# Zero-fills on the GpSimd queue between the row gathers of layers 0, 2 and 3, with their scratch view and semaphore

A Trainium2 kernel in raw Bass, reviewed for correctness before it was run.

## The reference

~~~python
import numpy as np
import jax
import jax.numpy as jnp
def _softmax(x, axis=-1):
    return jax.nn.softmax(x, axis=axis)
def _gelu(x):
    return jax.nn.gelu(x, approximate=True)
def _silu(x):
    return jax.nn.silu(x)
def _sigmoid(x):
    return jax.nn.sigmoid(x)
def _layernorm(x, axis=-1, eps=1e-05):
    m = jnp.mean(x, axis=axis, keepdims=True)
    v = jnp.var(x, axis=axis, keepdims=True)
    return (x - m) / jnp.sqrt(v + eps)
def _scatter_add(tgt, idx, src, axis=0):
    return tgt.at[idx].add(src)
def _segment_sum(src, seg, n):
    return jax.ops.segment_sum(src, seg, n)
kernel_name = 'mk_gnn_preln_d4_gnn_r8_3b8757'
def setup_inputs(seed: int=0):
    np.random.seed(seed)
    _w = jnp.asarray
    def _rec_inputs():
        import jax
        import jax.numpy as jnp
        _gk = jax.random.key(seed)
        x = -0.0005121 + 1.001 * jax.random.normal(jax.random.fold_in(_gk, 1), (12500, 32), jnp.float32)
        src = jax.random.randint(jax.random.fold_in(_gk, 2), (400000,), 0, 12500, jnp.int32)
        dst = jax.random.randint(jax.random.fold_in(_gk, 3), (400000,), 0, 12500, jnp.int32)
        _o = jnp.argsort(dst, stable=True)
        src = src[_o]
        dst = dst[_o]
        edge_attr_3 = 0.000549083 + 1.00031 * jax.random.normal(jax.random.fold_in(_gk, 12), (400000, 3), jnp.float32)
        edge_attr_32 = jax.random.uniform(jax.random.fold_in(_gk, 13), (400000, 32), jnp.float32, 0.0, 1)
        edge_attr_5 = -0.000325185 + 1.00005 * jax.random.normal(jax.random.fold_in(_gk, 14), (400000, 5), jnp.float32)
        edge_weight1 = 0.000452788 + 0.999756 * jax.random.normal(jax.random.fold_in(_gk, 16), (400000, 1), jnp.float32)
        return (x, src, dst, edge_attr_3, edge_attr_32, edge_attr_5, edge_weight1)
    x, src, dst, edge_attr_3, edge_attr_32, edge_attr_5, edge_weight1 = _rec_inputs()
    def _L0_gnn_setup():
        import jax, jax.numpy as jnp
        import numpy as np
        N_NODES = 12500
        N_EDGES = 200000
        D_FEAT = 32
        key = jax.random.key(seed)
        k1, k2, k3, k4 = jax.random.split(key, 4)
        rel = jax.random.normal(k1, (N_NODES, D_FEAT), dtype=jnp.float32)
        pattern = jax.random.uniform(k2, (N_EDGES, D_FEAT), dtype=jnp.float32)
        src = jax.random.randint(k3, (N_EDGES,), 0, N_NODES, dtype=jnp.int64)
        dst = jax.random.randint(k4, (N_EDGES,), 0, N_NODES, dtype=jnp.int64)
        return {'rel': rel, 'pattern': pattern, 'src': src, 'dst': dst}
    _L0_gnn_all = _L0_gnn_setup()
    _L0_gnn_in = {k: v for k, v in _L0_gnn_all.items() if k in ()}
    del _L0_gnn_all
    def _L1_gnn_setup():
        import jax, jax.numpy as jnp
        import numpy as np
        N = 12500
        E = 200000
        D = 32
        key = jax.random.key(seed)
        k_x, k_e, kq, kk, kv, ko = jax.random.split(key, 6)
        s = 1.0 / np.sqrt(D).astype(np.float32)
        x = jax.random.normal(k_x, (N, D), dtype=jnp.float32)
        edge_index = jax.random.randint(k_e, (2, E), 0, N, dtype=jnp.int64)
        Wq = jax.random.normal(kq, (D, D), dtype=jnp.float32) * s
        Wk = jax.random.normal(kk, (D, D), dtype=jnp.float32) * s
        Wv = jax.random.normal(kv, (D, D), dtype=jnp.float32) * s
        Wo = jax.random.normal(ko, (D, D), dtype=jnp.float32) * s
        return {'x': x, 'edge_index': edge_index, 'Wq': Wq, 'Wk': Wk, 'Wv': Wv, 'Wo': Wo}
    _L1_gnn_all = _L1_gnn_setup()
    _L1_gnn_in = {k: v for k, v in _L1_gnn_all.items() if k in ('Wq', 'Wk', 'Wv', 'Wo')}
    del _L1_gnn_all
    def _L2_gnn_setup():
        import jax, jax.numpy as jnp
        import numpy as np
        import math
        N_NODES = 12500
        N_EDGES = 200000
        IN_DIM = 32
        OUT_DIM = 32
        key = jax.random.key(seed)
        k1, k2, k3, k4 = jax.random.split(key, 4)
        X = jax.random.normal(k1, (N_NODES, IN_DIM), dtype=jnp.float32)
        src_idx = jax.random.randint(k2, (N_EDGES,), 0, N_NODES, dtype=jnp.int64)
        dst_idx = jax.random.randint(k3, (N_EDGES,), 0, N_NODES, dtype=jnp.int64)
        stdv = 1.0 / math.sqrt(OUT_DIM)
        W = jax.random.uniform(k4, (IN_DIM, OUT_DIM), dtype=jnp.float32, minval=-stdv, maxval=stdv)
        return {'X': X, 'W': W, 'src_idx': src_idx, 'dst_idx': dst_idx}
    _L2_gnn_all = _L2_gnn_setup()
    _L2_gnn_in = {k: v for k, v in _L2_gnn_all.items() if k in ('W',)}
    del _L2_gnn_all
    def _L3_gnn_setup():
        import jax, jax.numpy as jnp
        import numpy as np
        import math
        M = 8
        COMBOS = [(0, 0, 0), (0, 1, 1), (1, 0, 1), (1, 1, 0), (1, 1, 1), (2, 1, 1)]
        def _cg_coeff(j1, m1, j2, m2, j3, m3):
            if m3 != m1 + m2:
                return 0.0
            f = math.factorial
            vmin = max(0, j2 - j3 - m1, j1 + m2 - j3)
            vmax = min(j1 + j2 - j3, j1 - m1, j2 + m2)
            pref = (2 * j3 + 1) * f(j3 + j1 - j2) * f(j3 - j1 + j2) * f(j1 + j2 - j3) / f(j1 + j2 + j3 + 1)
            pref *= f(j3 + m3) * f(j3 - m3) * f(j1 - m1) * f(j1 + m1) * f(j2 - m2) * f(j2 + m2)
            s = 0.0
            for v in range(vmin, vmax + 1):
                s += (-1) ** v / (f(v) * f(j1 + j2 - j3 - v) * f(j1 - m1 - v) * f(j2 + m2 - v) * f(j3 - j2 + m1 + v) * f(j3 - j1 - m2 + v))
            return math.sqrt(pref) * s
        def _su2_cg(l1, l2, l3):
            C = np.zeros((2 * l1 + 1, 2 * l2 + 1, 2 * l3 + 1), dtype=np.complex128)
            for m1 in range(-l1, l1 + 1):
                for m2 in range(-l2, l2 + 1):
                    m3 = m1 + m2
                    if -l3 <= m3 <= l3:
                        C[m1 + l1, m2 + l2, m3 + l3] = _cg_coeff(l1, m1, l2, m2, l3, m3)
            return C
        def _qmat(l):
            q = np.zeros((2 * l + 1, 2 * l + 1), dtype=np.complex128)
            for m in range(-l, 0):
                q[l + m, l + abs(m)] = 1 / np.sqrt(2)
                q[l + m, l - abs(m)] = -1j / np.sqrt(2)
            q[l, l] = 1.0
            for m in range(1, l + 1):
                q[l + m, l + abs(m)] = (-1) ** m / np.sqrt(2)
                q[l + m, l - abs(m)] = 1j * (-1) ** m / np.sqrt(2)
            return (-1j) ** l * q
        def _so3_cg(l1, l2, l3):
            C = np.einsum('ij,kl,mn,ikn->jlm', _qmat(l1), _qmat(l2), np.conj(_qmat(l3)).T, _su2_cg(l1, l2, l3))
            assert np.abs(C.imag).max() < 1e-06
            C = C.real
            return C / np.linalg.norm(C)
        CG = {c: jnp.asarray(_so3_cg(*c), dtype=jnp.float32) for c in COMBOS}
        N, E = (12500, 200000)
        ks = jax.random.split(jax.random.key(seed), 6)
        return {'node_irreps': jax.random.normal(ks[0], (N, 4 * M), jnp.float32), 'edge_index': jax.random.randint(ks[1], (2, E), 0, N, dtype=jnp.int32), 'sh0': jax.random.normal(ks[2], (E, 1), jnp.float32), 'sh1': jax.random.normal(ks[3], (E, 3), jnp.float32), 'sh2': jax.random.normal(ks[4], (E, 5), jnp.float32), 'W': jax.random.normal(ks[5], (len(COMBOS), M, M), jnp.float32)}
    _L3_gnn_all = _L3_gnn_setup()
    _L3_gnn_in = {k: v for k, v in _L3_gnn_all.items() if k in ('W',)}
    del _L3_gnn_all
    return {'x': x, 'src': src, 'dst': dst, 'edge_attr_3': edge_attr_3, 'edge_attr_32': edge_attr_32, 'edge_attr_5': edge_attr_5, 'edge_weight1': edge_weight1, 'L1_gnn_Wq': _L1_gnn_in['Wq'], 'L1_gnn_Wk': _L1_gnn_in['Wk'], 'L1_gnn_Wv': _L1_gnn_in['Wv'], 'L1_gnn_Wo': _L1_gnn_in['Wo'], 'L2_gnn_W': _L2_gnn_in['W'], 'L3_gnn_W': _L3_gnn_in['W']}
def reference(x, src, dst, edge_attr_3, edge_attr_32, edge_attr_5, edge_weight1, L1_gnn_Wq, L1_gnn_Wk, L1_gnn_Wv, L1_gnn_Wo, L2_gnn_W, L3_gnn_W):
    import jax
    import jax.numpy as jnp
    def _L0_gnn_ref(rel, pattern, src, dst):
        import jax, jax.numpy as jnp
        import numpy as np
        N_NODES = 12500
        N_EDGES = 200000
        D_FEAT = 32
        msg = rel[src] * pattern
        sums = jax.ops.segment_sum(msg, dst, num_segments=N_NODES)
        deg = jax.ops.segment_sum(jnp.ones((msg.shape[0],), msg.dtype), dst, num_segments=N_NODES)
        h_N = sums / jnp.maximum(deg, 1.0)[:, None]
        return h_N + rel
    def _L1_gnn_ref(x, edge_index, Wq, Wk, Wv, Wo):
        import jax, jax.numpy as jnp
        import numpy as np
        N = 12500
        E = 200000
        D = 32
        sender, receiver = (edge_index[0], edge_index[1])
        n = x.shape[0]
        scale = x.shape[1] ** (-0.5)
        Q = x @ Wq
        K = x @ Wk
        V = x @ Wv
        scores = jnp.sum(Q[receiver] * K[sender], axis=1) * scale
        smax = jax.ops.segment_max(scores, receiver, num_segments=n)
        alpha = jnp.exp(scores - smax[receiver])
        Z = jax.ops.segment_sum(alpha, receiver, num_segments=n)
        alpha = alpha / (Z[receiver] + 1e-06)
        out = jax.ops.segment_sum(alpha[:, None] * V[sender], receiver, num_segments=n)
        return x + out @ Wo
    def _L2_gnn_ref(X, W, src_idx, dst_idx):
        import jax, jax.numpy as jnp
        import numpy as np
        import math
        N_NODES = 12500
        N_EDGES = 200000
        IN_DIM = 32
        OUT_DIM = 32
        agg = jax.ops.segment_sum(X[src_idx], dst_idx, num_segments=N_NODES)
        return agg @ W
    def _L3_gnn_ref(node_irreps, edge_index, sh0, sh1, sh2, W):
        import jax, jax.numpy as jnp
        import numpy as np
        import math
        M = 8
        COMBOS = [(0, 0, 0), (0, 1, 1), (1, 0, 1), (1, 1, 0), (1, 1, 1), (2, 1, 1)]
        def _cg_coeff(j1, m1, j2, m2, j3, m3):
            if m3 != m1 + m2:
                return 0.0
            f = math.factorial
            vmin = max(0, j2 - j3 - m1, j1 + m2 - j3)
            vmax = min(j1 + j2 - j3, j1 - m1, j2 + m2)
            pref = (2 * j3 + 1) * f(j3 + j1 - j2) * f(j3 - j1 + j2) * f(j1 + j2 - j3) / f(j1 + j2 + j3 + 1)
            pref *= f(j3 + m3) * f(j3 - m3) * f(j1 - m1) * f(j1 + m1) * f(j2 - m2) * f(j2 + m2)
            s = 0.0
            for v in range(vmin, vmax + 1):
                s += (-1) ** v / (f(v) * f(j1 + j2 - j3 - v) * f(j1 - m1 - v) * f(j2 + m2 - v) * f(j3 - j2 + m1 + v) * f(j3 - j1 - m2 + v))
            return math.sqrt(pref) * s
        def _su2_cg(l1, l2, l3):
            C = np.zeros((2 * l1 + 1, 2 * l2 + 1, 2 * l3 + 1), dtype=np.complex128)
            for m1 in range(-l1, l1 + 1):
                for m2 in range(-l2, l2 + 1):
                    m3 = m1 + m2
                    if -l3 <= m3 <= l3:
                        C[m1 + l1, m2 + l2, m3 + l3] = _cg_coeff(l1, m1, l2, m2, l3, m3)
            return C
        def _qmat(l):
            q = np.zeros((2 * l + 1, 2 * l + 1), dtype=np.complex128)
            for m in range(-l, 0):
                q[l + m, l + abs(m)] = 1 / np.sqrt(2)
                q[l + m, l - abs(m)] = -1j / np.sqrt(2)
            q[l, l] = 1.0
            for m in range(1, l + 1):
                q[l + m, l + abs(m)] = (-1) ** m / np.sqrt(2)
                q[l + m, l - abs(m)] = 1j * (-1) ** m / np.sqrt(2)
            return (-1j) ** l * q
        def _so3_cg(l1, l2, l3):
            C = np.einsum('ij,kl,mn,ikn->jlm', _qmat(l1), _qmat(l2), np.conj(_qmat(l3)).T, _su2_cg(l1, l2, l3))
            assert np.abs(C.imag).max() < 1e-06
            C = C.real
            return C / np.linalg.norm(C)
        CG = {c: jnp.asarray(_so3_cg(*c), dtype=jnp.float32) for c in COMBOS}
        N, E = (node_irreps.shape[0], edge_index.shape[1])
        src = node_irreps[edge_index[0]]
        feats = {0: src[:, :M][:, :, None], 1: src[:, M:].reshape(E, M, 3)}
        sh = {0: sh0, 1: sh1, 2: sh2}
        msg = {0: jnp.zeros((E, M, 1), node_irreps.dtype), 1: jnp.zeros((E, M, 3), node_irreps.dtype)}
        for idx, (le, ln, lo) in enumerate(COMBOS):
            base = jnp.einsum('ijk,ei,emj->emk', CG[le, ln, lo], sh[le], feats[ln])
            msg[lo] = msg[lo] + jnp.einsum('io,eik->eok', W[idx], base)
        tgt = edge_index[1]
        agg0 = jax.ops.segment_sum(msg[0].reshape(E, M), tgt, num_segments=N)
        agg1 = jax.ops.segment_sum(msg[1].reshape(E, 3 * M), tgt, num_segments=N)
        return jnp.concatenate([agg0, agg1], axis=1)
    edge_index = jnp.stack([src, dst])
    h = jnp.maximum(_layernorm(x, axis=-1), 0.0)
    x = x + _L0_gnn_ref(h, edge_attr_32, src, dst)
    h = jnp.maximum(_layernorm(x, axis=-1), 0.0)
    x = x + _L1_gnn_ref(h, edge_index, L1_gnn_Wq, L1_gnn_Wk, L1_gnn_Wv, L1_gnn_Wo)
    h = jnp.maximum(_layernorm(x, axis=-1), 0.0)
    x = x + _L2_gnn_ref(h, L2_gnn_W, src, dst)
    h = jnp.maximum(_layernorm(x, axis=-1), 0.0)
    x = x + _L3_gnn_ref(h, edge_index, edge_weight1, edge_attr_3, edge_attr_5, L3_gnn_W)
    return x
_drawn_inputs = setup_inputs
def setup_inputs(seed=0):
    import zlib
    import numpy as np
    out = dict(_drawn_inputs(seed))
    spreads = {}
    factors = {'edge_attr_32': 4.846, 'L1_gnn_Wk': 3.029}
    for name, (base, spread) in spreads.items():
        noise = np.random.default_rng([zlib.crc32(name.encode()), seed]).standard_normal(out[name].shape)
        drawn = base * np.exp(spread * noise) if base else spread * noise
        out[name] = jnp.asarray(drawn.astype(out[name].dtype))
    for name, factor in factors.items():
        out[name] = (out[name] * factor).astype(out[name].dtype)
    return out
~~~

## The kernel before

This version passed the check below.

Parts that the change does not touch are left out, as marked.

~~~python
from contextlib import ExitStack
import math
import numpy as np
import concourse.bass as bass
from concourse import mybir
F32 = mybir.dt.float32
I32 = mybir.dt.int32
I16 = mybir.dt.int16
BF16 = mybir.dt.bfloat16
F32R = mybir.dt.float32r
ALU = mybir.AluOpType
ACT = mybir.ActivationFunctionType
AX_X = mybir.AxisListType.X
P = 128
D = 32
G = 4
J = 25
CH = D * J
RING = 5
LAYERS = 4
PT = 14
SH = 9
BIG = 1.0e30
H0 = 14
PE_COLS = ((6,) * RING, (4,) * RING, (6,) * RING, (2,) * RING)
PE_MAX = max(max(c) for c in PE_COLS)
BIT_BUFS = (3, 2, 3, 2)
TILE_BUFS = (3, 4, 3, 2)
LN_EPS = 1.0e-5
Z_EPS = 1.0e-6
START = 1
HALF = CH // 2
M_COL, Z_COL = D, D + D // 2
LAYER3_TERMS = [(0, 0), (0, 1)] + [(c, i) for c in (1, 2, 3) for i in (2, 3, 4)] + [(c, 5) for c in range(4, 9)]
def gnn_kernel(nc, x_in, src_c, src_pe, dst_c, dst_w, pattern_c, sh_c, wq, wk, wv, wo, w2, w3,
               c_ones, c_tri, c_group, c_iota, c_half, c_sel, c_expand, c_coupling, c_target, out):
    KT = x_in.shape[1]
    NCH = src_c.shape[0]
    TURNS = NCH // RING
    PIECES = KT // PT
    N_PAD = KT * P
    GE = NCH * CH
    E = G * GE
    PC = PT * D
    H1 = KT // H0
    KEYS = PE_MAX * (NCH + 2)
    assert NCH % RING == 0 and KT % PT == 0 and all(sum(PE_COLS[l]) % b[l] == 0 for l in range(LAYERS) for b in (TILE_BUFS, BIT_BUFS))
    assert all(len(set(PE_COLS[l])) == 1 and PE_COLS[l][0] % TILE_BUFS[l] == 0 for l in range(LAYERS))
    h_table = nc.dram_tensor("h_table", [N_PAD, D], F32, kind="Internal").ap()
    q_table = nc.dram_tensor("q_table", [N_PAD, D], F32, kind="Internal").ap()
    q_edges = nc.dram_tensor("q_edges", [E + N_PAD, D], F32, kind="Internal").ap()
    key_rows = nc.dram_tensor("key_rows", [NCH + 2, PE_MAX * P], I16, kind="Internal").ap()
    sums = nc.dram_tensor("sums", [E, D], F32, kind="Internal").ap()
    attn = nc.dram_tensor("attn", [E, 2 * D], F32, kind="Internal").ap()
    q_chunks = q_edges[0:E, :].rearrange("(c p j) f -> c p (j f)", p=P, j=J)
    sums_chunks = sums.rearrange("(c p j) f -> c p (j f)", p=P, j=J)
    attn_chunks = attn.rearrange("(c p j) f -> c p (j f)", p=P, j=J)
    with ExitStack() as ctx:
        def sb(name, shape, dt=F32):
            return ctx.enter_context(nc.sbuf_tensor(name, shape, dt))
        def sem(name):
            return ctx.enter_context(nc.semaphore(name))
        def sems(name, n=RING):
            return [sem(f"{name}{r}") for r in range(n)]
        xs = sb("xs", [P, KT, D])
        end_row = sb("end_row", [P, KT], I32)
        begin_row = sb("begin_row", [P, KT], I32)
        part_mask = sb("part_mask", [P, 4, KT])
        part_mean = sb("part_mean", [P, 4, KT])
        counts = sb("counts", [P, KT])
        border = sb("border", [P, 3, 2 * D])
        ln = sb("ln", [P, 4, PT])
        aw = sb("aw", [P, 6, PT])
        idx = sb("idx", [P, RING, J], I32)
        first_idx = sb("first_idx", [G, 1], I32)
        first_q = sb("first_q", [G, D])
        rows = sb("rows", [P, RING, CH])
        edge_in = sb("edge_in", [P, RING, CH])
        dwin = sb("dwin", [P, RING, CH + 1], I32)
        outs = sb("outs", [P, RING, 2 * CH])
        node_rows = outs[:, :, :].rearrange("p r c -> p (r c)")
        h_parts = sb("h_parts", [P, 2, KT * D], F32R)
        keys = sb("keys", [P, RING, PE_MAX * P], I16)
        h0_of = sb("h0_of", [P, KEYS], I16)
        h0_mask = sb("h0_mask", [P, PE_MAX, H0])
        tile_rows = sb("tile_rows", [P, H0 * D])
        target = sb("target", [P, H1, 2], I16)
        one_hots = [sb(f"one_hot{b}", [P, H1, P], F32R) for b in range(max(TILE_BUFS))]
        bit_hots = [sb(f"bit_hot{b}", [P, H1, P], BF16)[:, :, :] for b in range(2)]
        work = sb("work", [P, 14, CH])
        (hT, qT, keep, qh, prod, u, d, Z, ph, O, mz_m, mz, nb, s_sb) = (work[:, k, :] for k in range(14))
        one_hot_lo = work[:, 5:7, :].rearrange("p a c -> p (a c)").bitcast(BF16).rearrange("p (j n) -> p j n", n=P)
        one_hot_hi = work[:, 7:9, :].rearrange("p a c -> p (a c)").bitcast(BF16)[:, 0:J * KT]\
            .rearrange("p (j n) -> p j n", n=KT)
        node_work = work[:, 10:14, :].rearrange("p a c -> p (a c)")[:, 0:6 * PC].rearrange("p (a c) -> p a c", c=PC)
        h_new, nT, nt = node_work[:, 0:2, :], node_work[:, 2:4, :], node_work[:, 4:6, :]
        mx = sb("mx", [P, CH + 1])
        carry = sb("carry", [P, 4])
        sh_parts, shT = u[:, 0:CH // 2].bitcast(BF16), u[:, CH // 2:CH].bitcast(BF16)
        sh_rest = d[:, 0:J * SH].rearrange("p (j c) -> p j c", c=SH)
        rise = qT
        weighted = [qT, qh, prod]
        bit_hots.append(nb[:, 0:H1 * P // 2].bitcast(BF16).rearrange("p (h n) -> p h n", n=P))
        spare = work[:, 13, 6 * PC - 3 * CH:CH]
        dst_t = spare[:, 0:RING * J].bitcast(I32).rearrange("p (r j) -> p r j", j=J)
        dst_parts = spare[:, RING * J:RING * J + 2 * J].bitcast(I32).rearrange("p (a j) -> p a j", j=J)
        dst_pairs = spare[:, RING * J + 2 * J:RING * J + 4 * J].bitcast(I16).rearrange("p (a j b) -> p a j b", j=J, b=2)
        part_bias = hT[:, 0:4 * KT].rearrange("p (a k) -> p a k", k=KT)
        ones, tri = mx[:, 0:P], mx[:, P:2 * P]
        group_ones = sb("group_ones", [P, P])
        iota = sb("iota", [P, P], I16)
        half = sb("half", [P, 3])
        sel = sb("sel", [P, SH, P], BF16)
        staged = [0]
        def stage(parts, *shape):
            n = int(np.prod(shape))
            at, staged[0] = staged[0], staged[0] + n
            flat = node_rows[0:parts, at:at + n]
            return flat if len(shape) == 1 else flat.rearrange("p (a b) -> p a b", b=shape[1])
        sel_f = stage(P, SH * P)
        expand = stage(8, P)
        coupling = stage(P, len(LAYER3_TERMS), D)
        eps = sb("eps", [P, 1])
        w_in = stage(D, 4, D)
        w_t = stage(D, 3, D)
        w_t_wide = stage(D, 2, P)
        w3_in = stage(8, 6, 8)
        w3_wide = stage(8, 6, D)
        w3_full = stage(P, 6, D)
        t_sum = stage(P, SH, D)
        t_tmp = stage(P, D)
        early = work[:, 2:10, :].rearrange("p a c -> p (a c)")[:, 0:6 * KEYS].rearrange("p (a k) -> p a k", a=3)
        src_i, src_f = [early[:, k, :].bitcast(I32) for k in (0, 1)], [early[:, k, :] for k in (2, 1)]
        key_i16 = stage(P, -(-KEYS // 2)).bitcast(I16)[:, 0:KEYS]
        bd_q = sb("bd_q", [P, P])
        bd_vo = sb("bd_vo", [P, P])
        bd_w2 = sb("bd_w2", [P, P])
        bd_t = sb("bd_t", [P, SH, P])
        banks = [ctx.enter_context(nc.psum_tensor(f"bank{b}", [P, 512], F32)) for b in range(6)]
        bcast = banks[0:3]
        tile_banks = banks[3:6] + banks[0:2]
        node_ps = banks[5]
        acc = ctx.enter_context(nc.psum_tensor("acc", [P, 2, 512], F32))
        consts_loaded, weights_loaded, x_loaded = sem("consts_loaded"), sem("weights_loaded"), sem("x_loaded")
        zeros_ready, q_zeroed = sem("zeros_ready"), sem("q_zeroed")
        idx_loaded, dwin_loaded, edge_loaded = sems("idx_loaded"), sems("dwin_loaded"), sems("edge_loaded")
        dst_loaded = sems("dst_loaded")
        rows_gathered = [sems(f"rows_gathered{a}_") for a in range(2)]
        chunk_begun = sem("chunk_begun")
        parts_ready, keys_ready, keys_stored, keys_loaded = sem("parts_ready"), sem("keys_ready"), sem("keys_stored"), sems("keys_loaded")
        one_hot_made, one_hot_cast, tile_ready, tile_used, picked = sem("one_hot_made"), sem("one_hot_cast"), sem("tile_ready"), sem("tile_used"), sem("picked")
        rows_used, edge_used, keep_ready = sems("rows_used"), sems("edge_used"), sems("keep_ready")
        outs_ready, outs_stored = sems("outs_ready"), sems("outs_stored")
        one_hot_ready, counts_ready, counts_added = sem("one_hot_ready"), sem("counts_ready"), sem("counts_added")
        prod_ready, score_ready, score_copied, nb_ready = sem("prod_ready"), sem("score_ready"), sem("score_copied"), sem("nb_ready")
        decay_in, decay_ready, p_in, p_ready = sem("decay_in"), sem("decay_ready"), sem("p_in"), sem("p_ready")
        mx_ready, rise_ready, mz_m_ready = sem("mx_ready"), sem("rise_ready"), sem("mz_m_ready")
        shT_ready = sem("shT_ready")
        bcast_ready, weighted_ready, weighted_used = sems("bcast_ready", 3), sems("weighted_ready", 3), sems("weighted_used", 3)
        msg_copied = sem("msg_copied")
        mask_made = sem("mask_made")
        step = sem("step")
        h_ready, h_stored = sem("h_ready"), sems("h_stored", 2)
        q_ready, q_stored, q_scattered = sem("q_ready"), sem("q_stored"), sem("q_scattered")
        first_loaded, first_gathered, first_stored = sem("first_loaded"), sem("first_gathered"), sem("first_stored")
        node_index_ready, node_gathered = sem("node_index_ready"), sems("node_gathered", PIECES)
        border_loaded = sem("border_loaded")
        prep_lhs, prep_ps = sem("prep_lhs"), sem("prep_ps")
        var_ready, std_ready = sem("var_ready"), sem("std_ready")
        part_in, part_exp = sem("part_in"), sem("part_exp")
        mix_in, mix_ps, mix_out = sem("mix_in"), sem("mix_ps"), sem("mix_out")
        x_ready, x_stored = sem("x_ready"), sem("x_stored")
        block = ctx.enter_context(nc.Block())
        def use(l, t, more=0):
            return t + (l * TURNS + 1 + more)
        def gathers(l, t, r):
            each = 16 * (J - PE_COLS[l][r])
            return t * each + (each + (16 * TURNS * (J - PE_COLS[l - 2][r]) if l >= 2 else 0))
        per_turn = [sum(c) for c in PE_COLS]
        tile_base = [sum(TURNS * per_turn[k] + PE_COLS[k][0] for k in range(l)) for l in range(LAYERS + 1)]
        def first_tile(l, chunk):
            return chunk // RING * per_turn[l] + sum(PE_COLS[l][0:chunk % RING])
        def tiles(l, chunk, which):
            return [first_tile(l, chunk) + q for q in which if q < PE_COLS[l][chunk % RING]]
        def place(l, i):
            chunk = max(c for c in range(3 * RING) if first_tile(l, c) <= i)
            return chunk, i - first_tile(l, chunk)
        one_hot_base = [tile_base[l] + sum(TILE_BUFS[0:l]) for l in range(LAYERS + 1)]
        def tile_no(base, l, t, i):
            return base[l] + i if t is None else t * per_turn[l] + (base[l] + i)
        def keys_use(l, t, chunk):
            n = l * (TURNS + (1 if chunk % RING < 2 else 0)) + chunk // RING + 1
            return n if t is None else t + n
        def chunk_no(l, t, r, more=0):
            return t * RING + (l * NCH + r + 1 + more)
        @block.sync
        def _(sp):
            sp.dma_start(xs[:, :, :], x_in).then_inc(x_loaded, 16)
            sp.dma_start(src_i[0], src_pe).then_inc(consts_loaded, 16)
            for tile, const in ((ones, c_ones), (tri, c_tri), (group_ones, c_group), (iota, c_iota), (half, c_half),
                                (expand, c_expand)):
                sp.dma_start(tile[:, :], const).then_inc(consts_loaded, 16)
            sp.dma_start(sel_f, c_sel).then_inc(consts_loaded, 16)
            sp.dma_start(coupling[:, :, :], c_coupling).then_inc(consts_loaded, 16)
            sp.dma_start(target[:, :, :], c_target).then_inc(consts_loaded, 16)
            for n, w in enumerate((wq, wk, wv, wo)):
                sp.dma_start(w_in[:, n, :], w).then_inc(weights_loaded, 16)
            sp.dma_start(w3_in[:, :, :], w3.rearrange("n i o -> i n o")).then_inc(weights_loaded, 16)
            sp.wait_ge(zeros_ready, 1)
            for g in range(G):
                sp.dma_start(bd_w2[D * g:D * g + D, D * g:D * g + D], w2).then_inc(weights_loaded, 16)
            sp.dma_start(first_idx[:, :], dst_c[0, 0:P:D, 0:1], allow_slow_non_contiguous=True).then_inc(first_loaded, 16)
            def store_h(n):
                q = n % PIECES
                sp.wait_ge(h_ready, n + 1)
                sp.dma_start(h_table[q * PT * P:(q + 1) * PT * P, :].rearrange("(k p) f -> p k f", p=P),
                             h_new[:, n % 2, :].rearrange("p (k f) -> p k f", f=D)).then_inc(h_stored[n % 2], 16)
            for q in range(PIECES):
                store_h(q)
            sp.wait_ge(keys_ready, 1)
            sp.dma_start(key_rows.rearrange("c k -> (c k)").rearrange("(p n) -> p n", p=P), key_i16).then_inc(keys_stored, 16)
            def load_keys(l, t, chunk):
                n = PE_COLS[l][chunk % RING] * P
                c = bass.ds(chunk if t is None else t * RING + chunk, 1)
                sp.dma_start(keys[:, chunk % RING, 0:n], key_rows[c, PE_MAX * P - n:PE_MAX * P].broadcast_to([P, n]))\
                    .then_inc(keys_loaded[chunk % RING], 16)
            for l in range(LAYERS):
                if l == 0:
                    sp.wait_ge(keys_stored, 16)
                else:
                    sp.wait_ge(one_hot_made, one_hot_base[l] + START)
                load_keys(l, None, 0)
                load_keys(l, None, 1)
                with sp.Fori(0, TURNS) as t:
                    for r in range(RING):
                        c = bass.ds(t * RING + r, 1)
                        sp.wait_ge(rows_used[r], use(l, t, START - 1))
                        sp.dma_start(idx[:, r, :], src_c[c].rearrange("o p j -> (o p) j")).then_inc(idx_loaded[r], 16)
                        sp.wait_ge(keep_ready[r], use(l, t, START - 1))
                        for g in range(G):
                            sp.dma_start(dwin[D * g:D * g + D, r, :],
                                         dst_w[c, g, :].broadcast_to([D, CH + 1])).then_inc(dwin_loaded[r], 16)
                        if l == 0:
                            sp.dma_start(edge_in[:, r, :], pattern_c[c].rearrange("o p c -> (o p) c")).then_inc(edge_loaded[r], 16)
                            sp.wait_ge(one_hot_ready, t * RING + START)
                            sp.dma_start(dst_t[:, r, :], dst_c[c].rearrange("o p j -> (o p) j")).then_inc(dst_loaded[r], 16)
                        if l == 1:
                            sp.wait_ge(first_stored, 16)
                            sp.wait_ge(edge_used[r], t + START)
                            sp.dma_start(edge_in[:, r, :], q_chunks[c].rearrange("o p c -> (o p) c")).then_inc(edge_loaded[r], 16)
                        if l == 3:
                            sp.wait_ge(edge_used[r], t + (TURNS + START))
                            sp.dma_start(edge_in[:, r, 0:J * SH], sh_c[c].rearrange("o p c -> (o p) c")).then_inc(edge_loaded[r], 16)
                        sp.wait_ge(one_hot_made, tile_no(one_hot_base, l, t, first_tile(l, max(r - 2, 0)) + START))
                        load_keys(l, t, r + 2)
                if l == 3:
                    sp.wait_ge(edge_used[0], 2 * TURNS + START)
                    sp.dma_start(edge_in[:, 0, 0:J * SH], sh_c[NCH]).then_inc(edge_loaded[0], 16)
                for r in range(RING):
                    sp.wait_ge(outs_stored[r], 16 * (l + 1) * TURNS + START)
                if l == 1:
                    last = attn_chunks[NCH - 1:NCH, D - 1:3 * D:D, (J - 1) * 2 * D:J * 2 * D]
                    sp.dma_start(border[:, :, :], last.broadcast_to([P, 3, 2 * D])).then_inc(border_loaded, 16)
                else:
                    last = sums_chunks[NCH - 1:NCH, D - 1:3 * D:D, (J - 1) * D:J * D]
                    sp.dma_start(border[:, :, 0:D], last.broadcast_to([P, 3, D])).then_inc(border_loaded, 16)
                for q in range(PIECES):
                    if l < LAYERS - 1:
                        store_h((l + 1) * PIECES + q)
                    if l == 0:
                        sp.wait_ge(q_ready, q + 1)
                        sp.dma_start(q_table[q * PT * P:(q + 1) * PT * P, :].rearrange("(k p) f -> p k f", p=P),
                                     node_rows[:, q * PC:(q + 1) * PC].rearrange("p (k f) -> p k f", f=D)).then_inc(q_stored, 16)
                    if l == LAYERS - 1:
                        sp.wait_ge(x_ready, q + 1)
                        sp.dma_start(out[:, q * PT:(q + 1) * PT, :], xs[:, q * PT:(q + 1) * PT, :]).then_inc(x_stored, 16)
            sp.wait_ge(x_stored, 16 * PIECES)
        @block.gpsimd
        def _(pool):
            for l in range(LAYERS):
                if l == 1:
                    pool.wait_ge(q_zeroed, 16 * TURNS)
                    for q in range(PIECES):
                        pool.wait_ge(q_ready, q + 1)
                        for k in range(q * PT, (q + 1) * PT):
                            nc.gpsimd.indirect_dma_start(
                                out=q_edges[:, :], out_offset=bass.IndirectOffsetOnAxis(ap=begin_row[:, k:k + 1], axis=0),
                                in_=node_rows[:, k * D:(k + 1) * D], in_offset=None).then_inc(q_scattered, 16)
                    pool.wait_ge(first_loaded, 16)
                    pool.wait_ge(q_stored, 16 * PIECES)
                    nc.gpsimd.indirect_dma_start(
                        out=first_q[:, :], out_offset=None, in_=q_table[:, :],
                        in_offset=bass.IndirectOffsetOnAxis(ap=first_idx[:, :], axis=0)).then_inc(first_gathered, 16)
                    pool.wait_ge(first_gathered, 16)
                    pool.wait_ge(q_scattered, 16 * KT)
                    pool.dma_start(q_chunks[0, 0:P:D, 0:D], first_q[:, :]).then_inc(first_stored, 16)
                for a in range(2):
                    pool.wait_ge(h_stored[a], 16 * ((PIECES * (l + 1) + 1 - a) // 2))
                with pool.Fori(0, TURNS) as t:
                    for r in range(RING):
                        pool.wait_ge(rows_used[r], use(l, t, START - 1))
                        pool.wait_ge(idx_loaded[r], use(l, t) * 16)
                        pool.sem_inc(chunk_begun, 1)
                        for j in range(J - PE_COLS[l][r]):
                            nc.gpsimd.indirect_dma_start(
                                out=rows[:, r, j * D:(j + 1) * D], out_offset=None, in_=h_table[:, :],
                                in_offset=bass.IndirectOffsetOnAxis(ap=idx[:, r, j:j + 1], axis=0)).then_inc(rows_gathered[l % 2][r], 16)
                if l == 0:
                    pool.wait_ge(node_index_ready, 1)
                for r in range(RING):
                    pool.wait_ge(outs_stored[r], 16 * (l + 1) * TURNS + START)
                table, width = (attn, 2 * D) if l == 1 else (sums, D)
                for k in range(KT):
                    nc.gpsimd.indirect_dma_start(
                        out=node_rows[:, k * width:(k + 1) * width], out_offset=None, in_=table[:, :],
                        in_offset=bass.IndirectOffsetOnAxis(ap=end_row[:, k:k + 1], axis=0)).then_inc(node_gathered[k // PT], 16)
        @block.scalar
        def _(act):
            for s in (*outs_stored, score_copied, msg_copied):
                act.sem_inc(s, START)
            def std(n):
                act.wait_ge(var_ready, n + 1)
                nc.scalar.activation(ln[:, 2, :], ln[:, 1, :], ACT.Sqrt, bias=eps[:, :], scale=1.0 / D).then_inc(std_ready, 1)
            def mix_copy(n, scale):
                act.wait_ge(mix_ps, n + 1)
                nc.scalar.activation(nT[:, 1, :], node_ps[:, 0:PC], ACT.Copy, scale=scale).then_inc(mix_out, 1)
            def store(l, t, r, chunks, width):
                act.wait_ge(outs_ready[r], use(l, t))
                act.dma_start(chunks[bass.ds(t * RING + r, 1)].rearrange("o p c -> (o p) c"),
                              outs[:, r, 0:width]).then_inc(outs_stored[r], 16)
            def cast_one_hot(l, t, i):
                act.wait_ge(one_hot_made, tile_no(one_hot_base, l, t, i + 1 + START))
                nc.scalar.activation(one_hots[i % TILE_BUFS[l]][:, :, :], bit_hots[i % BIT_BUFS[l]], ACT.Copy).then_inc(one_hot_cast, 1)
            def cast_first(l):
                for i in range(PE_COLS[l][0] + TILE_BUFS[l]):
                    cast_one_hot(l, None, i)
            def cast_next(l, t, r, which):
                for i in tiles(l, r + 1, which):
                    cast_one_hot(l, t, i + TILE_BUFS[l])
            for q in range(PIECES):
                std(q)
            act.wait_ge(zeros_ready, 1)
            cast_first(0)
            with act.Fori(0, TURNS) as t:
                act.dma_start(q_edges[bass.ds(t * (RING * P * J), RING * P * J), :].rearrange("(p r a) f -> p r (a f)", p=P, r=RING),
                              qT.unsqueeze(1).broadcast_to([P, RING, CH])).then_inc(q_zeroed, 16)
                for r in range(RING):
                    cast_next(0, t, r, range(PE_MAX))
                    store(0, t, r, sums_chunks, CH)
            for q in range(PIECES):
                std(PIECES + q)
                mix_copy(q, float(D) ** -0.5)
            cast_first(1)
            with act.Fori(0, TURNS) as t:
                for r in range(RING):
                    n = chunk_no(0, t, r)
                    act.wait_ge(keep_ready[r], use(1, t, START))
                    nc.scalar.activation(nb, keep, ACT.Copy, scale=BIG, bias=-BIG).then_inc(nb_ready, 1)
                    act.wait_ge(score_ready, n)
                    nc.scalar.activation(s_sb.rearrange("p (a c) -> p a c", a=2), acc[:, :, 0:HALF], ACT.Copy).then_inc(score_copied, 1)
                    cast_next(1, t, r, range(2))
                    act.wait_ge(rise_ready, n)
                    nc.scalar.activation(d, rise, ACT.Relu, scale=-1.0).then_inc(p_in, 1)
                    nc.scalar.activation(u, rise, ACT.Relu).then_inc(decay_in, 1)
                    act.wait_ge(p_in, n)
                    nc.scalar.activation(d, d, ACT.Exp, scale=-1.0).then_inc(p_ready, 1)
                    act.wait_ge(decay_in, n)
                    nc.scalar.activation(u, u, ACT.Exp, scale=-1.0).then_inc(decay_ready, 1)
                    nc.scalar.activation(mz_m, mx[:, 1:CH + 1], ACT.Copy, scale=half[:, 0:1]).then_inc(mz_m_ready, 1)
                    cast_next(1, t, r, range(2, PE_MAX))
                    store(1, t, r, attn_chunks, 2 * CH)
            for q in range(PIECES):
                act.wait_ge(part_in, q + 1)
                nc.scalar.activation(aw[:, 0:4, :], aw[:, 0:4, :], ACT.Exp).then_inc(part_exp, 1)
                mix_copy(PIECES + q, 1.0)
                std(2 * PIECES + q)
            cast_first(2)
            with act.Fori(0, TURNS) as t:
                for r in range(RING):
# ... lines 380 to 392 left out
        def _(pe):
            for s in weighted_used:
                pe.sem_inc(s, START)
            pe.wait_ge(prep_lhs, 1)
            nc.tensor.matmul(acc[:, 0, 0:D], w_t_wide[:, 0, :], w_t[:, 1, :], start=True, stop=True)
# ... lines 398 to 401 left out
            def gather_tile(l, c, i):
# ... lines 403 to 406 left out
                for h1 in range(H1):
                    for part in range(2):
                        last = nc.tensor.matmul(tile_banks[b][:, 0:H0 * D], one_hots[b][:, h1, :],
                                                h_parts[:, part, h1 * H0 * D:(h1 + 1) * H0 * D],
                                                start=(h1 == 0 and part == 0), stop=(h1 == H1 - 1 and part == 1))
                last.then_inc(tile_ready, 1)
            def gather_first(l):
                pe.wait_ge(parts_ready, PIECES * (l + 1))
# ... lines 415 to 420 left out
            gather_first(0)
            with pe.Fori(0, NCH) as c:
                gather_next(0, c, range(2))
                pe.wait_ge(one_hot_ready, c + (1 + START))
                pe.wait_ge(counts_added, c + START)
                for j in range(J):
                    last = nc.tensor.matmul(acc[:, 0, 0:KT], one_hot_lo[:, j, :], one_hot_hi[:, j, :],
                                            start=(j == 0), stop=(j == J - 1))
                last.then_inc(counts_ready, 1)
                gather_next(0, c, range(2, PE_COLS[0][0]))
            pe.wait_ge(counts_added, NCH + START)
            nc.tensor.matmul(acc[:, 0, 0:KT], tri[:, :], counts[:, :], start=True, stop=True)
            nc.tensor.matmul(acc[:, 1, 0:KT], ones, counts[:, :], start=True, stop=True).then_inc(prep_ps, 1)
# ... lines 434 to 438 left out
            gather_first(1)
            with pe.Fori(0, NCH) as c:
                gather_next(1, c, range(PE_COLS[1][0]))
                pe.wait_ge(prod_ready, c + 1)
                pe.wait_ge(score_copied, c + START)
                for a in range(2):
                    last = nc.tensor.matmul(acc[:, a, 0:HALF], group_ones[:, :], prod[:, a * HALF:(a + 1) * HALF],
                                            start=True, stop=True)
                last.then_inc(score_ready, 1)
            for q in range(PIECES):
                mix(PIECES + q, bd_vo)
            gather_first(2)
            with pe.Fori(0, NCH) as c:
                gather_next(2, c, range(PE_COLS[2][0]))
            for q in range(PIECES):
# ... lines 454 to 467 left out
            gather_first(3)
            with pe.Fori(0, NCH) as c:
                gather_next(3, c, range(1))
                for n in range(3):
# ... lines 472 to 480 left out
        def _(v):
            for s in (*rows_used, *keep_ready, *edge_used, *weighted_ready, one_hot_ready, one_hot_made, counts_added):
                v.sem_inc(s, START)
            steps = [0]
            def link(ins):
# ... lines 486 to 554 left out
            def pick(l, t, i):
                (chunk, q), b = place(l, i), i % TILE_BUFS[l]
                if q == 0:
                    mask_h0(l, t, chunk)
                    v.wait_ge(mask_made, (t * RING if t is not None else 0) + (l * (NCH + 1) + chunk + 1))
                v.wait_ge(tile_ready, tile_no(tile_base, l, t, i + 1))
                if t is not None or tile_base[l] + i > 0:
# ... lines 562 to 586 left out
            for k in range(3):
                last = nc.vector.tensor_copy(w3_wide[:, :, 8 + k:D:3], w3_in[:, :, :])
            link(last)
            for n, m in ((0, 0), (1, 2)):
                last = nc.vector.tensor_copy(w_t_wide[:, n, :].rearrange("p (g f) -> p g f", g=G),
                                             w_t[:, m:m + 1, :].broadcast_to([D, G, D]))
            last.then_inc(prep_lhs, 1)
            v.wait_ge(prep_ps, 1)
            for g in range(G):
# ... lines 596 to 606 left out
            for g in range(G):
                q = slice(D * g, D * g + D)
                last = nc.vector.tensor_copy(bd_t[q, :, q], t_sum[q, :, :])
            link(last)
            nc.vector.memset(aw[:, :, :], 0.0).then_inc(prep_lhs, 1)
            def start_chunk(l, t, r):
# ... lines 613 to 617 left out
            with v.Fori(0, TURNS) as t:
                for r in range(RING):
# ... lines 620 to 629 left out
                    for to, of, n in ((one_hot_lo, 0, P), (one_hot_hi, 1, KT)):
                        last = nc.vector.tensor_tensor(pairs(to), dst_pairs[:, of, :, :].unsqueeze(2).broadcast_to([P, J, n // 2, 2]),
                                                       pairs(iota[:, 0:n].unsqueeze(1)).broadcast_to([P, J, n // 2, 2]), ALU.is_equal)
                    last.then_inc(one_hot_ready, 1)
                    pick_next(0, t, r, range(2))
                    wait_rows(0, t, r)
# ... lines 636 to 650 left out
                    assert at[0] == per_chunk
            steps[0] += NCH * per_chunk
            v.wait_ge(prep_ps, 2)
            A = [work[:, k, 0:KT] for k in (2, 3, 4, 5, 6, 7, 8, 9)]
# ... lines 655 to 732 left out
            with v.Fori(0, TURNS) as t:
                for r in range(RING):
# ... lines 735 to 764 left out
                    then(nc.vector.tensor_copy(mx[:, 0:1], mx[:, CH:CH + 1]))
                    then(nc.vector.scalar_tensor_tensor(out=mz, in0=Z, scalar=half[:, 1:2], in1=mz_m, op0=ALU.mult, op1=ALU.add))
                    v.wait_ge(outs_stored[r], t * 16 + (1 * TURNS * 16 + START))
                    row = outs[:, r, :].rearrange("p (j f) -> p j f", j=J)
                    then(nc.vector.transpose(row[:, :, 0:D], by_edge(O)))
                    nc.vector.transpose(row[:, :, D:2 * D], by_edge(mz)).then_inc(outs_ready[r], 1)
                    assert at[0] == per_chunk1
            steps[0] += NCH * per_chunk1
            link(nc.vector.tensor_scalar(part_bias, part_mask[:, :, :], BIG, -BIG, ALU.mult, ALU.add))
            for q in range(PIECES):
# ... lines 775 to 809 left out
            with v.Fori(0, TURNS) as t:
                for r in range(RING):
# ... lines 812 to 822 left out
                    assert at[0] == per_chunk2
            steps[0] += NCH * per_chunk2
            for q in range(PIECES):
                x, ks = node_start(2, q)
# ... lines 827 to 850 left out
            with v.Fori(0, TURNS) as t:
                for r in range(RING):
# ... lines 853 to 872 left out
                    assert at[0] == per_chunk3
            steps[0] += NCH * per_chunk3
            for q in range(PIECES):
                x, ks = node_start(3, q)
# ... lines 877 to 879 left out
def coupling_coefficients():
# ... lines 881 to 891 left out
    def complex_cg(l1, l2, l3):
        C = np.zeros((2 * l1 + 1, 2 * l2 + 1, 2 * l3 + 1), np.complex128)
# ... lines 894 to 909 left out
    for l1, l2, l3 in ((0, 0, 0), (0, 1, 1), (1, 0, 1), (1, 1, 0), (1, 1, 1), (2, 1, 1)):
        C = np.einsum("ij,kl,mn,ikn->jlm", to_real(l1), to_real(l2), np.conj(to_real(l3)).T, complex_cg(l1, l2, l3)).real
# ... lines 912 to 947 left out
_INS = ("x_in", "src_c", "src_pe", "dst_c", "dst_w", "pattern_c", "sh_c", "wq", "wk", "wv", "wo", "w2", "w3",
        "c_ones", "c_tri", "c_group", "c_iota", "c_half", "c_sel", "c_expand", "c_coupling", "c_target")
def laid_out(a):
    n, e = a["x"].shape[0], a["src"].shape[0]
    KT = -(-n // (P * PT)) * PT
    NCH = e // (G * CH)
    assert NCH * G * CH == e and NCH % RING == 0
    def by_chunk(edges):
        return edges.reshape(G, NCH, D, J, -1).transpose(1, 0, 2, 3, 4).reshape(NCH, P, -1)
    dst = a["dst"]
    before = np.concatenate([np.full(1, -1, dst.dtype), dst[:-1]]).reshape(G, NCH, CH)[:, :, :1]
    windows = np.concatenate([before, dst.reshape(G, NCH, CH)], axis=2).transpose(1, 0, 2)
    sh = np.concatenate([a["edge_weight1"], a["edge_attr_3"], a["edge_attr_5"]], axis=1)
    sh_c = by_chunk(sh)
    src_c = by_chunk(a["src"])
    pe_cols = np.concatenate([src_c, src_c, src_c])[0:NCH + 2, :, J - PE_MAX:J]
    src_pe = np.concatenate([pe_cols.transpose(0, 2, 1).reshape(P, -1), pe_cols.transpose(1, 0, 2).reshape(P, -1)], axis=1)
    x = np.concatenate([a["x"], np.zeros((KT * P - n, D), a["x"].dtype)])
# ... lines 966 to 973 left out
def kernel(**inputs):
# ... lines 975 to 979 left out
    args = [nc.dram_tensor(name, a.shape, mybir.dt.from_np(a.dtype), kind="ExternalInput").ap() for name, a in arrays.items()]
    args.append(nc.dram_tensor("out", arrays["x_in"].shape, F32, kind="ExternalOutput").ap())
# ... lines 982 to 986 left out
~~~

## The change

The change spaces out the indirect row gathers that GpSimd issues in layers 0, 2 and 3 by putting a small `memset` of one 32-column slice after each gather. The zeros go to `pause`, a view of `mz_m`, which only the attention layer uses as a chunk buffer. A new semaphore `paused` counts one chunk of fills at a time, so that a chunk's fills wait for the previous chunk's. It also holds the node gathers of those layers until the last fill has landed.

~~~diff
--- before.py
+++ after.py
@@ -98,8 +98,9 @@
         carry = sb("carry", [P, 4])
         sh_parts, shT = u[:, 0:CH // 2].bitcast(BF16), u[:, CH // 2:CH].bitcast(BF16)
         sh_rest = d[:, 0:J * SH].rearrange("p (j c) -> p j c", c=SH)
         rise = qT
+        pause = mz_m.rearrange("p (j f) -> p j f", f=D)
         weighted = [qT, qh, prod]
         bit_hots.append(nb[:, 0:H1 * P // 2].bitcast(BF16).rearrange("p (h n) -> p h n", n=P))
         spare = work[:, 13, 6 * PC - 3 * CH:CH]
         dst_t = spare[:, 0:RING * J].bitcast(I32).rearrange("p (r j) -> p r j", j=J)
@@ -145,9 +146,9 @@
         zeros_ready, q_zeroed = sem("zeros_ready"), sem("q_zeroed")
         idx_loaded, dwin_loaded, edge_loaded = sems("idx_loaded"), sems("dwin_loaded"), sems("edge_loaded")
         dst_loaded = sems("dst_loaded")
         rows_gathered = [sems(f"rows_gathered{a}_") for a in range(2)]
-        chunk_begun = sem("chunk_begun")
+        chunk_begun, paused = sem("chunk_begun"), sem("paused")
         parts_ready, keys_ready, keys_stored, keys_loaded = sem("parts_ready"), sem("keys_ready"), sem("keys_stored"), sems("keys_loaded")
         one_hot_made, one_hot_cast, tile_ready, tile_used, picked = sem("one_hot_made"), sem("one_hot_cast"), sem("tile_ready"), sem("tile_used"), sem("picked")
         rows_used, edge_used, keep_ready = sems("rows_used"), sems("edge_used"), sems("keep_ready")
         outs_ready, outs_stored = sems("outs_ready"), sems("outs_stored")
@@ -276,8 +277,10 @@
                         sp.dma_start(out[:, q * PT:(q + 1) * PT, :], xs[:, q * PT:(q + 1) * PT, :]).then_inc(x_stored, 16)
             sp.wait_ge(x_stored, 16 * PIECES)
         @block.gpsimd
         def _(pool):
+            pool.sem_inc(paused, START)
+            paused_chunks = 0
             for l in range(LAYERS):
                 if l == 1:
                     pool.wait_ge(q_zeroed, 16 * TURNS)
                     for q in range(PIECES):
@@ -299,13 +302,22 @@
                 with pool.Fori(0, TURNS) as t:
                     for r in range(RING):
                         pool.wait_ge(rows_used[r], use(l, t, START - 1))
                         pool.wait_ge(idx_loaded[r], use(l, t) * 16)
+                        if l != 1:
+                            pool.wait_ge(paused, t * RING + (paused_chunks + r + START))
                         pool.sem_inc(chunk_begun, 1)
                         for j in range(J - PE_COLS[l][r]):
                             nc.gpsimd.indirect_dma_start(
                                 out=rows[:, r, j * D:(j + 1) * D], out_offset=None, in_=h_table[:, :],
                                 in_offset=bass.IndirectOffsetOnAxis(ap=idx[:, r, j:j + 1], axis=0)).then_inc(rows_gathered[l % 2][r], 16)
+                            if l != 1:
+                                last = nc.gpsimd.memset(pause[:, j, :], 0.0)
+                        if l != 1:
+                            last.then_inc(paused, 1)
+                if l != 1:
+                    paused_chunks += NCH
+                    pool.wait_ge(paused, paused_chunks + START)
                 if l == 0:
                     pool.wait_ge(node_index_ready, 1)
                 for r in range(RING):
                     pool.wait_ge(outs_stored[r], 16 * (l + 1) * TURNS + START)
~~~

## The check

The check is the build for the chip, then a run in the instruction-level simulator with its race detector on. The run must end, and the outputs must be finite and agree with the reference within bounds. The ways it can end:

A. it passes
B. a data race: two accesses to the same memory (SBUF, PSUM or DRAM) that nothing orders, a PSUM bank conflict among them
C. a semaphore race: a wait that different increments can meet, or an increment or clear that is not ordered with a wait and can change what the wait sees
D. deadlock or hang: instructions wait on each other for ever, whether the build finds the cycle, the simulator stops, or the run times out
E. NaN or inf turns up in an output or on the way
F. wrong values: finite, but they differ from the reference by more than the check allows
G. a read of memory that was never written or still holds another tile's data, or an access out of bounds
H. the build refuses the kernel: no space, an operand or instruction that the hardware rules do not allow, or a check of the builder such as low-precision accumulation
I. the chip stops the program with an error

## The review, before the run

**What the new writes touch.** In the tuple over `work`, `mz_m` is index 10, so `pause` is all 800 columns of `work[:, 10, :]`. The same bytes carry another name: `node_work` starts at `work[:, 10:14, :]`, and `h_new` is its first two pieces. With PC = 14 * 32 = 448:
- `h_new[:, 0, :]` is columns 0 to 447, under `pause[:, 0:14, :]`.
- `h_new[:, 1, :]` is columns 448 to 895, under `pause[:, 14:25, :]` for its first 352 columns.

The fills therefore have to be ordered against every user of `h_new`, as well as against layer 1's `mz_m`.

**Counts of `paused`.** Pool adds START = 1, then 1 per chunk. Chunk n of the paused layers waits for n + 1, that is, all earlier chunks' fills. NCH is 125, so the tail waits are 126, 251 and 376, matching `paused_chunks + START`. Layer 1 neither adds nor waits. All increments and waits are on Pool, with no cycle. Safe.

**Fill against fill.** Slices within a chunk are disjoint. The next chunk waits on the last fill's increment. Each Q7 core also owns its own 16 partitions (the Trainium skill, "GPSIMD Engine Reference"), so no core reaches another's bytes. Safe.

**End of a layer.** Pool waits on `paused` before it issues the node gathers. If `node_start` takes `node_gathered` first, Vector's next writes to `h_new` follow every fill. The same chain covers ScalarE's `mz_m` write in layer 1. Safe on the visible code.

**Start of a layer, store side.** Pool waits `h_stored[a]` for every piece before the loop, so SP's DMA out of `h_new` has finished reading. Safe.

**Start of a layer, Vector side: the least trusted place.** Vector also turns `h_new` into `h_parts`, the two F32R parts read by the gather matmuls. That work has its own semaphore, `parts_ready`, which PE waits on in `pe.wait_ge(parts_ready, PIECES * (l + 1))`. Two separate signals suggest that `h_ready` is raised when `h_new` is written. The split would then follow, its remainder step still reading `h_new`. The producing lines are elided, so this order is inferred.

Pool never waits on `parts_ready`. Its links to Vector at the first chunk of layer 2 or 3 are:
- `h_stored`, which follows only `h_ready`.
- `rows_used[0]` at l * 25 + 1, reached in the previous layer's chunk loop.
- `idx_loaded[0]`, issued by SP after `h_ready`, `rows_used` and `one_hot_made` at `one_hot_base[l] + START`, which also dates from the previous loop.

None follows the split of the last piece. PIECES is 7. Layer 2's last piece is n = 20, in `h_new[:, 0, :]`, under fills j = 0 to 13. Layer 3's is n = 27, in `h_new[:, 1, :]`, under fills j = 14 to 22. The store takes about two microseconds, so timing would probably hide the overlap and the values would survive. A detector that asks for an ordering edge would still report a Pool write against a Vector read.

Layer 0 may be protected if Vector raises `keys_ready` after its split, because SP waits on it before loading `idx`.

Before the change this order did no harm. Vector itself rewrote `h_new`, and layer 1's ScalarE write to `mz_m` follows Vector signals of that layer.

**Other aliases.** `early` and `A` stay in `work[2:10]`. The one-hot buffers use rows 5 to 8, the third bit buffer row 12 and `spare` row 13. No visible line of layers 0, 2 or 3 uses `mz_m` in the chunk loop.

**Build and numerics.** The operand is fp32 SBUF, 128 partitions, unit step. About 131 semaphores are used, below the 256 on the core, of which some are reserved. PSUM is untouched, and nothing reads the zeros as data.

Chances: A 0.35, B 0.53, C 0.03, D 0.02, E 0.01, F 0.03, G 0.01, H 0.02, I 0.00.

Forecast: B.

## The result

The version failed with a data race.

~~~text
RaceCondition: Single-core race (core 0)
WRITE(work) without proper synchronization with prior op READ(work) which is DVE instruction #8267, but this WRITE is only synchronized with DVE instructions through #8265.
Prior Instruction I-8511 : DVE TensorTensor wait:S[step]>=2357 out=[dt.float32r@h_parts_set+5824:[[6272, 128], [1, 448]]] in=[dt.float32@work_set+8000:[[11200, 128], [1, 448]], dt.float32r@h_parts_set+2688:[[6272, 128], [1, 448]]] op=AluOpType.subtract  update:S[parts_ready]++1
Current Instruction I-2810 :  PL Memset out=[dt.float32@work_set+8000:[[11200, 128], [1, 32]]] mode=Const constant=0 
~~~

## The repair

A later version passed the same check. Against the failing version:

~~~diff
--- before.py
+++ after.py
@@ -293,18 +293,20 @@
                     pool.wait_ge(q_stored, 16 * PIECES)
                     nc.gpsimd.indirect_dma_start(
                         out=first_q[:, :], out_offset=None, in_=q_table[:, :],
                         in_offset=bass.IndirectOffsetOnAxis(ap=first_idx[:, :], axis=0)).then_inc(first_gathered, 16)
                     pool.wait_ge(first_gathered, 16)
                     pool.wait_ge(q_scattered, 16 * KT)
                     pool.dma_start(q_chunks[0, 0:P:D, 0:D], first_q[:, :]).then_inc(first_stored, 16)
                 for a in range(2):
                     pool.wait_ge(h_stored[a], 16 * ((PIECES * (l + 1) + 1 - a) // 2))
+                if l != 1:
+                    pool.wait_ge(parts_ready, PIECES * (l + 1))
                 with pool.Fori(0, TURNS) as t:
                     for r in range(RING):
                         pool.wait_ge(rows_used[r], use(l, t, START - 1))
                         pool.wait_ge(idx_loaded[r], use(l, t) * 16)
                         if l != 1:
                             pool.wait_ge(paused, t * RING + (paused_chunks + r + START))
                         pool.sem_inc(chunk_begun, 1)
                         for j in range(J - PE_COLS[l][r]):
                             nc.gpsimd.indirect_dma_start(
~~~

## Why

**The two names for one memory.** `pause = mz_m.rearrange("p (j f) -> p j f", f=D)` is row 10 of `work`, columns 8000 to 8799. `h_new` is the first two pieces of `node_work`, which starts at `work[:, 10:14, :]`. So `h_new[:, 0, :]` is columns 8000 to 8447, and the first fill, `pause[:, 0, :]`, is columns 8000 to 8031. The tool prints `work_set+8000` for both accesses, with 448 columns read and 32 written.

**Which read it is.** KT is 98, so one part of `h_parts` is 98 * 32 = 3136 columns. The subtract writes at 5824 = 3136 + 2688, and 2688 = 6 * 448. That is part 1 of piece 6, the last piece of a layer. Its inputs are `h_new[:, 0, :]` and part 0 of the same piece, at 2688. Piece 6 of layer l is n = 7l + 6 and lies in slot n % 2, so slot 0 means layer 0 (n = 6) or layer 2 (n = 20). The `step` wait of 2357 points to layer 2: `steps[0]` grows by `NCH * per_chunk`, with NCH = 125, only after a chunk loop. The code before the first loop is partly left out, so this is a strong inference, not a count.

**Order of events.**
1. Vector writes `h_new` for n = 20 and signals `h_ready`. That the signal comes before the split is inferred.
2. SP stores the piece and raises `h_stored[0]`.
3. Vector, independently, splits the piece into `h_parts`. The subtract, DVE #8267, raises `parts_ready`.
4. Pool passes its `h_stored`, `rows_used[0]`, `idx_loaded[0]` and `paused` waits, issues the first gather and then the first memset.

Step 4 follows step 2, but nothing puts it after step 3. The message says so: the memset is synchronized with Vector "through #8265", two instructions short. What #8266 is, the printed lines do not show.

Before the change Pool wrote nothing in these bytes, so `h_stored` was enough for gathers that read `h_table`.

**The repair.** `pool.wait_ge(parts_ready, PIECES * (l + 1))` stands before the chunk loop for l = 0, 2, 3, with values 7, 21 and 28. The subtract itself carries `S[parts_ready]++1`, and PE already waits on the same total before its gather matmuls. Once it is met, every piece of that layer has been split, so no Vector read of `h_new` for the split is outstanding when the first fill issues. This is a cure: it adds the missing edge from the last reader to the new writer and suppresses no check. One wait per layer is enough, because the next `h_new` writes come after the loop. Layer 1 is excluded because it has no fills.

The `paused` semaphore, its counts and its tail wait are unchanged in the repaired version. They order fill against fill and fill against the node gathers, and have no part in the fault.

**Not settled.** The run reports one pair. By slot arithmetic layer 3's last piece (n = 27, slot 1) meets fills j = 14 to 22 with the same missing edge, but no run shows it. Whether layer 0 was already ordered, for example through `keys_ready`, depends on lines left out.

## On a chip

The hazard is real on a chip, since the engines run independently, but it would probably stay hidden: by the Trainium skill ("DMA: Bandwidth & Descriptors") a DMA carries about 2 µs of fixed cost, while "VectorE: DVE Perf Modes" puts an fp32 `tensor_tensor` of 448 columns near 0.6 µs. If a fill did land first, the subtract would read zeros in that fill's columns of `h_new`, so the second part would cancel the first and the rows gathered by matmul would come out as zero for those nodes. No chip run is shown; the timing rests on those pages and the effect on the code.

## The review in hindsight

The review was right in letter, place and mechanism. The deciding step was to give `pause` and `h_new` column ranges and then list every user of `h_new`, not only the DMA that Pool already waited for. It noticed that `h_ready` and `parts_ready` are two signals, concluded that the split's "remainder step" could still be reading `h_new`, and named n = 20 in `h_new[:, 0, :]` under fills j = 0 to 13. The tool's subtract at `work_set+8000` and its memset fall exactly there.

It then went through Pool's waits one by one and found that "None follows the split of the last piece". It marked the split's place after `h_ready` as inferred, because those lines are left out; the message's "only synchronized with DVE instructions through #8265" bears it out. It also kept timing and ordering apart: values would probably survive, while a detector that asks for an edge would not be satisfied. No real flaw shows.

## What to carry to other kernels

When a change adds a writer to scratch memory, work out its column range and list every view of the same bytes, then every reader and writer of each view. A buffer that two consumers read, here a DMA store and a Vector split, is free only after both have finished reading; a wait on one covers the other only where the other's read is itself ordered before that signal. Where the later consumer already raises a semaphore on its last read, as `parts_ready` did, the new writer should wait on that too, beside its other waits.
